# A change to a kernel

A Trainium2 kernel in raw Bass. Each change is traced through the code before it is run; then its result is given, and at the end why.

## The inputs

From the reference program:

~~~python
kernel_name = 'mk_pixart_seq_d4_seqx_r8_c75a26'
~~~

The reference program's inputs, by name, type and shape:

~~~text
x: float32 [16, 256, 128]
ctx_1024: float32 [16, 1601, 128]
cond_1024: float32 [16, 128]
L0_xcond_Wq: float32 [128, 128]
L0_xcond_bq: float32 [128]
L0_xcond_Wkv: float32 [128, 256]
L0_xcond_bkv: float32 [256]
L0_xcond_Wp: float32 [128, 128]
L0_xcond_bp: float32 [128]
L0_xcond_Wss_q: float32 [128, 256]
L0_xcond_bss_q: float32 [256]
L0_xcond_Wss_kv: float32 [128, 256]
L0_xcond_bss_kv: float32 [256]
L1_xcond_adaln_w: float32 [128, 768]
L1_xcond_adaln_b: float32 [768]
L1_xcond_qkv_w: float32 [128, 384]
L1_xcond_qkv_b: float32 [384]
L1_xcond_sa_proj_w: float32 [128, 128]
L1_xcond_sa_proj_b: float32 [128]
L1_xcond_q_w: float32 [128, 128]
L1_xcond_q_b: float32 [128]
L1_xcond_kv_w: float32 [128, 256]
L1_xcond_kv_b: float32 [256]
L1_xcond_ca_proj_w: float32 [128, 128]
L1_xcond_ca_proj_b: float32 [128]
L1_xcond_fc1_w: float32 [128, 512]
L1_xcond_fc1_b: float32 [512]
L1_xcond_fc2_w: float32 [512, 128]
L1_xcond_fc2_b: float32 [128]
L2_xcond_W_mod: float32 [128, 768]
L2_xcond_b_mod: float32 [768]
L2_xcond_W_qkv: float32 [128, 384]
L2_xcond_b_qkv: float32 [384]
L2_xcond_W_proj: float32 [128, 128]
L2_xcond_b_proj: float32 [128]
L2_xcond_W_qc: float32 [128, 128]
L2_xcond_b_qc: float32 [128]
L2_xcond_W_kvc: float32 [128, 256]
L2_xcond_b_kvc: float32 [256]
L2_xcond_W_cproj: float32 [128, 128]
L2_xcond_b_cproj: float32 [128]
L2_xcond_W_mlp1: float32 [128, 512]
L2_xcond_b_mlp1: float32 [512]
L2_xcond_W_mlp2: float32 [512, 128]
L2_xcond_b_mlp2: float32 [128]
L3_xcond_ln_gamma: float32 [128]
L3_xcond_ln_beta: float32 [128]
L3_xcond_Wq: float32 [128, 128]
L3_xcond_Wk: float32 [128, 128]
L3_xcond_Wv: float32 [128, 128]
L3_xcond_router_W: float32 [384, 3]
L3_xcond_router_b: float32 [3]
L3_xcond_e_w1: float32 [3, 384, 256]
L3_xcond_e_b1: float32 [3, 256]
L3_xcond_e_w2: float32 [3, 256, 128]
L3_xcond_e_b2: float32 [3, 128]
L3_xcond_gate_w1: float32 [384, 128]
L3_xcond_gate_b1: float32 [128]
L3_xcond_gate_w2: float32 [128, 128]
L3_xcond_gate_b2: float32 [128]
L3_xcond_out_w: float32 [128, 128]
L3_xcond_out_b: float32 [128]
~~~

## The kernel

This version passes the check below. Parts that the changes do not touch are left out, as marked.

~~~python
import numpy as np
import concourse.bass as bass
from concourse import mybir
from contextlib import ExitStack
B, N, D = 16, 256, 128
S = 1601
H, HD = 16, 8
G = 4
NG = H // G
R9 = 9 * HD
MR = 96
SCALE = float(HD) ** -0.5
MLPW = 4 * D
RH = 2 * D
E3 = 3
FULL = S // 128
LAST = S - FULL * 128
LN_EXP = "natural_log_exp_and_others"
CHUNKS = [(0, 401), (401, 400), (801, 400), (1201, 400)]
CROSS_TILES = [128] * FULL + [LAST]
SELF_TILES = [128, 128]
M_L0 = dict(scq=0, shq=1, sck=2, shk=3)
M_L1 = dict(sh_a=4, sc_a=5, g_a=6, sh_m=7, sc_m=8, g_m=9)
M_L2 = dict(sh_a=10, sc_a=11, g_a=12, sh_m=13, sc_m=14, g_m=15)
NMOD = 16
MOD_SCALES = (0, 2, 5, 8, 11, 14)
ATT = ["a0", "s1", "c1", "s2", "c2"]
MLP = ["m1", "m2"]
STATS = ["stats%d" % t for t in range(FULL + 1)]
NO_BANK = ["square", "norm", "ctx_scale", "ctx_norm"] + STATS
PHASES = ("a0", "s1", "c1", "m1", "s2", "c2", "m2", "l3")
def _columns():
    cols, at = {}, 0
    main = [("mean", D), ("pick", G), ("ident", D), ("eps5", 1), ("eps6", 1), ("one", 1)]
    for a in ATT:
        main += [(a + "wq", D), (a + "wk", D), (a + "wv", D), (a + "wp", NG * D), (a + "bv", NG),
# ... lines 37 to 42 left out
    last, at3 = {}, 0
# ... lines 44 to 46 left out
        last[name] = (at3, n)
        at3 += n
    return cols, at, last, at3
COLS, NW, COLS3, NW3 = _columns()
SPLIT3 = COLS3["wq"][0]
NWM = NMOD * D + NMOD + B
class Count:
    def __init__(self, start, per, batches):
        self.start, self.per, self.batches = dict(start), per, batches
    def at(self, name, b, k):
        return self.start.get(name, 0) + b * self.per[name] + k
    def after(self):
        return {n: self.start.get(n, 0) + self.batches * p for n, p in self.per.items()}
class Phase:
    def __init__(self, name, start, before):
        self.name, self.before = name, before
        self.cross = name in ("a0", "c1", "c2")
        self.raw = name == "c1"
        self.tiles = CROSS_TILES if self.cross else SELF_TILES
        self.nt = len(self.tiles)
        self.nk = sum(self.tiles)
        self.eps = "eps5" if name == "a0" else "eps6"
        self.mod = {"a0": (0, 1), "s1": (5, 4), "s2": (11, 10)}.get(name)
        self.kvmod = (2, 3) if name == "a0" else None
        self.gate = {"s1": 6, "s2": 12}.get(name)
        self.layer = ATT.index(name)
        self.nm = 2 * G * len(CHUNKS) if self.cross else G
        ctx = self.cross and not self.raw
        if self.cross:
            self.prep = ["mean", "square", "var", "norm", "q"]
            if ctx:
                self.prep += STATS + ["ctx_scale", "ctx_norm", "t0", "t1", "t2", "t3"]
            self.prep += ["k0", "k1", "k2", "k3", "v0", "v1", "v2", "v3"]
        else:
            self.prep = ["mean", "square", "var", "norm", "q", "v0"]
        units = 5 if self.cross else 2
        self.key_stores = [(3, 0, CHUNKS[2][0]), (5, CHUNKS[2][0], S - CHUNKS[2][0])] if self.cross else [(2, 0, N)]
        self.c = Count(start, dict(
            scores_full=2 * self.nt * NG, probs_full=2 * self.nt * NG, pv_done=self.nt * NG,
            heads_copied=NG, group_done=NG, inverse_ready=1, max_full=self.nm * NG, max_done=self.nm * NG,
            shift_step=2 * NG, shift_ready=NG, rows_full=2 * NG, rows_done=2 * NG, values_packed=NG,
            squared=1, rstd_done=1, unit_done=1, normed=1 if self.mod else 0,
            rest_done=units, mid_done=units, low_done=units,
            ctx_loaded=0 if not self.cross else (16 if self.raw else 32),
            stats_done=1 if ctx else 0, stats_read=FULL + 1 if ctx else 0, ctx_log=1 if ctx else 0,
            ctx_rstd=1 if ctx else 0, ctx_offset=1 if ctx else 0, ctx_normed=1 if ctx else 0,
            split_stored=16 + 16 * len(self.key_stores), stream_done=1 if self.gate is not None else 0,
            **{"packed_loaded%d" % g: 64 for g in range(NG)}), B)
        self.shift_tile = self.nt - 2 if self.cross else self.nt - 1
    def after(self):
        return self.c.after()
    def maximum_at(self, slot):
        t, n = slot
        spread = max(n - 2, 1)
        return [j for j in range(self.nm) if min(j * spread // self.nm, n - 1) == t]
    def prep_slots(self, host):
        if host.cross:
            at = dict(mean=0, square=1, var=2, norm=2, q=6, v0=34)
            if self.cross:
                at.update({n: 5 + j * 8 // 13 for j, n in enumerate(STATS)})
                at.update(ctx_scale=12, ctx_norm=12, t0=18, t1=19, k0=20, t2=21, k1=22, t3=24, k2=26, k3=30)
                at.update(v1=36, v2=38, v3=41)
        else:
            at = dict(mean=0, square=0, var=1, norm=1, q=2, v0=6)
            if self.cross:
                at.update({n: 1 for n in STATS})
                at.update(ctx_scale=2, ctx_norm=2, t0=3, t1=3, t2=3, t3=3,
                          k0=4, k1=4, k2=5, k3=5, v0=6, v1=6, v2=7, v3=7)
        return [(at[n], "prep", n) for n in sorted(self.prep, key=lambda n: at[n])]
class Element:
    def __init__(self, ph, b, prev, nxt, misc):
        self.ph, self.b, self.prev, self.nxt, self.misc = ph, b, prev, nxt, misc
        pieces = []
        if ph is None:
            if nxt:
                pieces += [(0, "prep", n) for n in nxt[0].prep]
            if prev:
                pieces += [(0, "post", n) for n in ("d", "e0", "e1", "y")]
        else:
            if prev:
                at = dict(d=3, e0=5, e1=8, y=10) if ph.cross else dict(d=1, e0=2, e1=3, y=4)
                pieces += [(at[n], "post", n) for n in at]
            if nxt:
                pieces += nxt[0].prep_slots(ph)
        self.pieces = sorted(pieces, key=lambda x: x[0])
        self.uses = [(role, n) for _, role, n in self.pieces if n not in NO_BANK]
        self.slots = 1 if ph is None else ph.nt * NG
    def owner(self, role):
        return {"post": self.prev, "prep": self.nxt}[role]
    def use(self, role, name):
        return self.misc + self.uses.index((role, name))
    def here(self, slot):
        found = [(r, n) for s, r, n in self.pieces if s == slot]
        return found[:1], found[1:]
def elements(ph, misc, chained, follows):
    last = B - 1
    out = {}
    out["before"] = None if chained else Element(None, None, None, (ph, 0), misc)
    misc += 0 if chained else len(out["before"].uses)
    out["first"] = Element(ph, 0, (chained, last) if chained else None, (ph, 1), misc)
    misc += len(out["first"].uses)
    n = len(Element(ph, 1, (ph, 0), (ph, 2), 0).uses)
    out["middle"] = lambda i, m=misc: Element(ph, i, (ph, i + -1), (ph, i + 1), m + (i + -1) * n)
    misc += (B - 2) * n
    out["last"] = Element(ph, last, (ph, last - 1), (follows, 0) if follows else None, misc)
    misc += len(out["last"].uses)
    out["after"] = None if follows else Element(None, None, (ph, last), None, misc)
    misc += 0 if follows else len(out["after"].uses)
    return out, misc
class MlpPhase:
    def __init__(self, name, start):
        self.name = name
        self.mod, self.gate = ((8, 7), 9) if name == "m1" else ((14, 13), 15)
        self.c = Count(start, dict(
            mlp_mean=1, mlp_centered=1, mlp_squared=1, mlp_var=1, mlp_log=1, mlp_rstd=1, mlp_unit=1, mlp_normed=1,
            mlp_hidden=4, mlp_act=4, mlp_out=1, mlp_gated=1, stream_done=1), B // 2)
    def after(self):
        return self.c.after()
class LastPhase:
    def __init__(self, start):
        self.start = dict(start)
        norms = dict.fromkeys("""l_mean l_centered l_squared l_var l_log l_rstd l_unit l_normed l_q l_qf l_k
            l_qk""".split(), 1)
        self.c0 = Count(dict(l_centered=1), norms, B // 2)
        one = dict.fromkeys("""l_query l_shift l_shift_high l_shift_low l_rows l_rowed l_heads l_sum l_recip l_spread
            l_weighed l_ev l_evidence l_logits l_logit l_lmax l_lsub l_lexp l_lsum l_lrec l_prob""".split(), 1)
        nt = len(CROSS_TILES)
        one.update(l_max=2 * len(CHUNKS), l_maxed=2 * len(CHUNKS), l_scores=nt, l_probs=nt, l_pv=nt, l_acc=nt, l_pb=2,
                   l_pbc=2)
        self.c = Count({}, one, B)
        two = dict.fromkeys("""l_biases l_g2 l_tanh l_gate l_out l_delta l_stream""".split(), 1)
        two.update(l_hidden=7, l_silu=7, l_expert=3, l_w=3, l_routed=3)
        self.c2 = Count({}, two, B // 2)
        self.tail = dict(sum=1, spread=3, ev=5, logits=7, pb0=10, pb1=12)
        self.maxima = {4 + j: j for j in range(2 * len(CHUNKS))}
    def run(self, engine, step, experts):
        step(0, 0, False, True)
        step(1, 1, True, True)
        with engine.Fori(1, B // 2 - 1) as i:
            step(i * 2, 0, True, True)
            experts(i + -1)
            step(i * 2 + 1, 1, True, True)
        step(B - 2, 0, True, True)
        experts(B // 2 - 2)
        step(B - 1, 1, True, False)
def build(nc, xT, ctxN, ctxT, wmod, wmain, w3, outT, phases):
    f32, bf16 = mybir.dt.float32, mybir.dt.bfloat16
    ALU, ACT, AX = mybir.AluOpType, mybir.ActivationFunctionType, mybir.AxisListType
    ds = bass.ds
    start = dict(probs_full=2, pv_done=2, heads_copied=2, mlp_centered=1, mlp_gated=1)
    start["misc_full"] = 0
    names = {}
    plan = []
    for name in phases:
        before = plan[-1] if plan and isinstance(plan[-1], Phase) else None
        plan.append(Phase(name, start, before) if name in ATT else
                    MlpPhase(name, start) if name in MLP else LastPhase(start))
# ... lines 204 to 206 left out
    for k, ph in enumerate(plan):
# ... lines 208 to 210 left out
        ph.misc_after = misc
# ... lines 212 to 214 left out
    with ctx:
        def sb(name, shape, dt):
            return ctx.enter_context(nc.sbuf_tensor(name, shape, dt))
        sems = {}
        def sem(name):
            if name not in sems:
                sems[name] = ctx.enter_context(nc.semaphore(name))
            return sems[name]
        def wait(eng, name, n):
            if not (isinstance(n, int) and n <= 0):
                eng.wait_ge(sem(name), n)
        X = sb("X", [D, B * N], f32)
        W = sb("W", [128, NW], f32)
        MODT = sb("MODT", [D, NMOD * B], f32)
        KP = [sb("KP%d" % g, [128, G * S], bf16) for g in range(NG)]
        QP = [sb("QP%d" % g, [128, G * N], bf16) for g in range(NG)]
        VA = [sb("VA%d" % k, [128, len(CROSS_TILES), G, HD + 1], f32) for k in range(2)]
        VN = sb("VN", [128, len(CROSS_TILES), D], f32)
        P = [sb("P%d" % k, [128, G * N], f32) for k in range(2)]
        CN = sb("CN", [128, len(CROSS_TILES), D], f32)
        CT = sb("CT", [D, len(CROSS_TILES) * 128], f32)
        KSF = sb("KSF", [D, 3 * S + 1], bf16)
        KS = KSF[:, 0:3 * S].rearrange("p (r k) -> p r k", r=3)
        QS = sb("QS", [D, 3, N], bf16)
        REST = sb("REST", [D, N + S], f32)
        RS = [sb("RS%d" % g, [128, N], f32) for g in range(NG)]
        ON = [sb("ON%d" % g, [128, N], f32) for g in range(NG)]
        REC = sb("REC", [128, N], f32)
        RDN = sb("RDN", [128, 2 * H], f32)
        RDX = sb("RDX", [128, 2 * NG * 128], f32)
        BPT = sb("BPT", [D, len(ATT)], f32)
        XU = sb("XU", [D, N], f32)
        XC = sb("XC", [D, 2 * N], f32)
        SQ = sb("SQ", [D, 2 * N], f32)
        LG = sb("LG", [D, 2 * N], f32)
        RSTD = sb("RSTD", [D, 2 * N], f32)
        XN = sb("XN", [D, 2 * N], f32)
        XM = sb("XM", [D, 2 * N], f32)
        ST = sb("ST", [128, len(CROSS_TILES), 6], f32)
        MV = sb("MV", [128, len(CROSS_TILES), 2], f32)
        CL = sb("CL", [128, len(CROSS_TILES)], f32)
        KVM = sb("KVM", [D, 2], f32)
        CR = sb("CR", [128, len(CROSS_TILES)], f32)
        CO = sb("CO", [128, len(CROSS_TILES)], f32)
        MX = sb("MX", [128, 2 * G, len(CHUNKS)], f32)
        NMF = sb("NMF", [128, 2 * G], f32)
        NMB = [sb("NMB%d" % k, [128, 2 * G, 2], bf16) for k in range(2)]
        XMA = sb("XMA", [D, B * N], f32)
        HM = [P[k][:, r * 2 * N:(r + 1) * 2 * N] for k in range(2) for r in range(2)]
        IDB = sb("IDB", [128, 128], bf16)
        bank = [ctx.enter_context(nc.psum_tensor("bank%d" % k, [128, 512], f32)) for k in range(8)]
        SC, OB, MB, MISC = bank[0:2], bank[2:4], bank[4:7], bank[7]
        scr_k = nc.dram_tensor("scr_k", [3 * HD, H, S], bf16, kind="Internal").ap()
        scr_ks = nc.dram_tensor("scr_ks", [3 * HD, H, N], bf16, kind="Internal").ap()
        scr_q = nc.dram_tensor("scr_q", [3, HD, H, N], bf16, kind="Internal").ap()
        def w(name, k=0, n=None):
            at, width = COLS[name]
            return W[:, at + k:at + (width if n is None else k + n)]
        def modcol(k, b):
            return MODT[:, ds(b + k * B, 1)]
        def xcols(b, n=N):
            return X[:, ds(b * N, n)]
        def wait_apart(eng, name, n):
            eng.wait_ge(sem(name), n)
            eng.sem_inc(sem("passed"), 1)
        def stream_ready(eng, ph):
            if ph is not None:
                wait(eng, "misc_free", ph.misc_after)
                wait(eng, "stream_done", ph.after().get("stream_done", 0))
        def before(ph):
            k = plan.index(ph)
            return plan[k - 1] if k else None
        WM = sb("WM", [D, NWM], f32)
        CND = sb("CND", [D, 3 * B], f32)
        W3A = KP[0][:, :].bitcast(f32)[:, 0:SPLIT3]
        W3B = KP[1][:, :].bitcast(f32)[:, 0:NW3 - SPLIT3]
        HID = [KP[2][:, :].bitcast(f32)[:, u * 2 * N:(u + 1) * 2 * N] for u in range(6)]
        T3 = KP[3][:, :].bitcast(f32)
        HID.append(T3[:, 0:2 * N])
        PB = T3[:, 2 * N:8 * N].rearrange("p (e q) -> p e q", e=E3)
        NX = T3[:, 8 * N:10 * N]
        EV = T3[:, 10 * N:12 * N]
        CTX_N = [CN, VN]
        CTX_T = [CT[:, :], KSF[:, :].bitcast(f32)]
        ACC = [SQ[:, r * N:(r + 1) * N] for r in range(2)]
        QKS = [REST[:, r * N:(r + 1) * N] for r in range(2)]
        OBS = REST[:, 2 * N:3 * N]
        QKA = W[:, COLS["a0wq"][0]:COLS["a0wq"][0] + B * N]
        ROW = [sb("ROW%d" % r, [2, N], bf16) for r in range(2)]
        ONE2 = sb("ONE2", [2, 128], bf16)
        EA = sb("EA", [D, 7 * B], f32)
        EAP = sb("EAP", [D, 7, 2], f32)
        RA = sb("RA", [D, B * E3], f32)
        HGB = sb("HGB", [D, 1], f32)
        RD = sb("RD", [128, 2], f32)
        LT = sb("LT", [128, 5, 2 * E3], f32)
        COND = WM[:, NMOD * (D + 1):NWM]
        def w3c(name, k=0, n=None):
            at, width = COLS3[name]
            src, at = (W3A, at) if at < SPLIT3 else (W3B, at - SPLIT3)
            return src[:, at + k:at + (width if n is None else k + n)]
        XCS, SQS = [XC[:, :], P[0][:, 0:2 * N]], [SQ[:, :], P[0][:, 2 * N:4 * N]]
        LGS, RSTDS = [LG[:, :], P[1][:, 0:2 * N]], [RSTD[:, :], P[1][:, 2 * N:4 * N]]
        XNS, XMS = [XN[:, :], REST[:, 0:2 * N]], [XM[:, :], REST[:, 2 * N:4 * N]]
        def mlp_tensor(pe, ph):
            at = ph.c.at
            stream_ready(pe, before(ph))
            with pe.Fori(0, B // 4) as q:
                pe.wait_ge(sem("mlp_centered"), at("mlp_centered", q * 2, 0))
                for k in range(2):
                    nc.tensor.matmul(bank[k][:, :], w("mean"), X[:, ds(q * 4 * N + k * 2 * N, 2 * N)], start=True,
                                     stop=True).then_inc(sem("mlp_mean"), 1)
                for k in range(2):
                    pe.wait_ge(sem("mlp_squared"), at("mlp_squared", q * 2, k + 1))
                    nc.tensor.matmul(bank[2 + k][:, :], w("mean"), SQS[k], start=True, stop=True).then_inc(
                        sem("mlp_var"), 1)
            with pe.Fori(0, B // 2) as i:
# ... lines 332 to 388 left out
        def last_pair(i):
            return isinstance(i, int) and i == B // 2 - 1
        def last_sync(sp, ph):
            at, at2 = ph.c.at, ph.c2.at
            def load(b, r):
                sp.dma_start(CTX_T[r][:, 0:S], ctxT[ds(b, 1)].rearrange("o d s -> (o d) s")).then_inc(
                    sem("l_ctxT%d" % r), 16)
                sp.dma_start(CTX_N[r][:, 0:FULL, :], ctxN[ds(b, 1), 0:FULL * 128, :].rearrange(
                    "o (t p) d -> (o p) t d", p=128)).then_inc(sem("l_ctx%d" % r), 16)
                sp.dma_start(CTX_N[r][0:LAST, FULL, :], ctxN[ds(b, 1), FULL * 128:S, :].rearrange(
                    "o p d -> (o p) d")).then_inc(sem("l_ctx%d" % r), 16)
            def store(i):
                sp.wait_ge(sem("l_stream"), at2("l_stream", i, 1))
                sp.dma_start(outT[:, ds(i * 2 * N, 2 * N)], X[:, ds(i * 2 * N, 2 * N)]).then_inc(
                    sem("out_stored"), 16)
# ... lines 404 to 418 left out
        def last_tensor(pe, ph):
# ... lines 420 to 430 left out
            def norms(q):
                at0 = ph.c0.at
                pe.wait_ge(sem("l_centered"), at0("l_centered", q * 2, 0))
                for k in range(2):
                    nc.tensor.matmul(bank[k][:, :], w("mean"), X[:, ds(q * 4 * N + k * 2 * N, 2 * N)], start=True,
                                     stop=True).then_inc(sem("l_mean"), 1)
                for name, after, first in (("l_var", "l_squared", 2), ("l_q", "l_normed", 4), ("l_k", "l_qf", 6)):
                    for k in range(2):
                        lhsT, rhs = {"l_var": (w("mean"), SQS[k]), "l_k": (w3c("wkT"), XMS[k]),
                                     "l_q": (w3c("wq"), XMA[:, ds(q * 4 * N + k * 2 * N, 2 * N)])}[name]
                        pe.wait_ge(sem(after), at0(after, q * 2, k + 1))
                        nc.tensor.matmul(bank[first + k][:, :], lhsT, rhs, start=True, stop=True).then_inc(
                            sem(name), 1)
            def maximum(b, r, j):
                if j == 0:
                    pe.wait_ge(sem("l_query"), at("l_query", b, 1))
                    pe.wait_ge(sem("l_ctxT%d" % r), (b - r) * 8 + 16)
                    wait(pe, "l_rowed", at("l_rowed", b, 0))
                else:
                    wait(pe, "l_maxed", at("l_maxed", b, j - len(MB) + 1))
                qt, (c0, n) = j // len(CHUNKS), CHUNKS[j % len(CHUNKS)]
                nc.tensor.matmul(MB[j % 3][:, 0:n], QKS[r][:, qt * 128:(qt + 1) * 128], CTX_T[r][:, c0:c0 + n],
                                 start=True, stop=True).then_inc(sem("l_max"), 1)
            def rows(b, r):
                pe.wait_ge(sem("l_shift_low"), at("l_shift_low", b, 1))
                for qt in range(2):
                    last = nc.tensor.matmul(MB[2][0:2, qt * 128:(qt + 1) * 128], NMB[r][:, qt, :], IDB[:, :],
                                            start=True, stop=True)
                last.then_inc(sem("l_rows"), 1)
# ... lines 460 to 556 left out
            def one(at, b, name, after, k, *args, **kw):
                act.wait_ge(sem(after), at(after, b, k))
                nc.scalar.activation(*args, **kw).then_inc(sem(name), 1)
            def norms(q):
                at0 = ph.c0.at
                for k in range(2):
                    one(at0, q * 2, "l_squared", "l_centered", k + 1, SQS[k], XCS[k], ACT.Square)
                for k in range(2):
                    one(at0, q * 2, "l_log", "l_var", k + 1, LGS[k], bank[2 + k][:, :], ACT.Ln, bias=w("eps5"))
                    one(at0, q * 2, "l_rstd", "l_log", k + 1, RSTDS[k], LGS[k], ACT.Exp, scale=-0.5)
                for k in range(2):
                    one(at0, q * 2, "l_qf", "l_q", k + 1, XMS[k], bank[4 + k][:, :], ACT.Copy)
            def row(b, r):
                one(at, b, "l_rowed", "l_rows", 1, ROW[r][:, :], MB[2][0:2, 0:N], ACT.Copy)
            def tail(b, r, t):
                half = slice(r * N, (r + 1) * N)
                if t == ph.tail["ev"]:
                    one(at, b, "l_evidence", "l_ev", 1, EV[:, half], MISC[:, 0:N], ACT.Copy)
                elif t == ph.tail["logits"]:
                    one(at, b, "l_lexp", "l_lsub", 1, LT[:, 2, :], LT[:, 1, :], ACT.Exp)
                elif t == ph.tail["pb0"]:
                    one(at, b, "l_pbc", "l_pb", 1, PB[:, 0:2, half], MISC[:, :].rearrange("p (e q) -> p e q", e=2),
                        ACT.Copy)
                elif t == ph.tail["pb1"]:
                    one(at, b, "l_pbc", "l_pb", 2, PB[:, 2, half], MISC[:, 0:N], ACT.Copy)
# ... lines 582 to 628 left out
                def after(name, k):
                    dve.wait_ge(sem(name), ph.c0.at(name, q * 2, k + 1))
# ... lines 631 to 645 left out
            def after_b(b, name, k=1):
                dve.wait_ge(sem(name), at(name, b, k))
            def query(b, r):
                nc.vector.tensor_scalar(QKS[r], QKA[:, ds(b * N, N)], 1.0, None, ALU.mult).then_inc(sem("l_query"), 1)
            def maximum(b, r, j):
                qt, c = j // len(CHUNKS), j % len(CHUNKS)
                after_b(b, "l_max", j + 1)
                nc.vector.tensor_reduce(MX[:, qt, c:c + 1], MB[j % 3][:, 0:CHUNKS[c][1]], AX.X, ALU.max).then_inc(
                    sem("l_maxed"), 1)
            def shifts(b, r):
                after_b(b, "l_maxed", 2 * len(CHUNKS))
                nc.vector.tensor_reduce(NMF[:, 0:2], MX[:, 0:2, :], AX.X, ALU.max, negate=True).then_inc(
                    sem("l_shift"), 1)
                after_b(b, "l_shift")
                nc.vector.tensor_copy(NMB[r][:, 0:2, 0], NMF[:, 0:2]).then_inc(sem("l_shift_high"), 1)
                after_b(b, "l_shift_high")
                nc.vector.tensor_tensor(NMB[r][:, 0:2, 1], NMF[:, 0:2], NMB[r][:, 0:2, 0], ALU.subtract).then_inc(
                    sem("l_shift_low"), 1)
            def tail(b, r, t):
                def after(name, k=1):
                    after_b(b, name, k)
# ... lines 667 to 754 left out
        def _(sp):
# ... lines 756 to 759 left out
            def prepare(el):
                ph, b = el.nxt
                at = ph.c.at
                if ph.cross:
                    wait(sp, "misc_full", el.misc)
                    if ph.raw:
# ... lines 766 to 778 left out
                sp.dma_start(scr_q.rearrange("a d h q -> (d h) a q"), QS[:, :, :]).then_inc(sem("split_stored"), 16)
                kscr = scr_k if ph.cross else scr_ks
                for made, k0, n in ph.key_stores:
                    sp.wait_ge(sem("low_done"), at("low_done", b, made))
                    sp.dma_start(kscr[:, :, k0:k0 + n].rearrange("(r d) h k -> (d h) r k", r=3),
                                 KS[:, :, k0:k0 + n]).then_inc(sem("split_stored"), 16)
                sp.wait_ge(sem("split_stored"), at("split_stored", b, ph.c.per["split_stored"]))
                for g in range(NG):
                    if el.ph is None:
                        sp.wait_ge(sem("packs_set"), 2)
                        stream_ready(sp, before(ph))
                    else:
                        sp.wait_ge(sem("scores_full"), el.ph.c.at("scores_full", el.b, 2 * el.ph.nt * (g + 1)))
                    sp.dma_start(KP[g][0:R9, 0:G * ph.nk], kscr[:, G * g:G * g + G, :].rearrange(
                        "r h k -> r (h k)").unsqueeze(0).to_broadcast([3, 3 * HD, G * ph.nk])).then_inc(
                        sem("packed_loaded%d" % g), 16)
# ... lines 795 to 819 left out
        def _(pe):
# ... lines 821 to 830 left out
            def piece(el, role, name):
# ... lines 832 to 835 left out
                wait(pe, "misc_free", use)
                if name == "mean":
                    if ph.before and ph.before.gate is not None:
                        pe.wait_ge(sem("stream_done"), ph.before.c.at("stream_done", b, 1))
                    last = nc.tensor.matmul(MISC[:, 0:N], w("mean"), xcols(b), start=True, stop=True)
                elif name == "var":
                    pe.wait_ge(sem("squared"), at("squared", b, 1))
                    last = nc.tensor.matmul(MISC[:, 0:N], w("mean"), SQ[:, 0:N], start=True, stop=True)
                elif name == "q":
                    done = "normed" if ph.mod else "unit_done"
                    pe.wait_ge(sem(done), at(done, b, 1))
                    last = nc.tensor.matmul(MISC[:, 0:N], w(ph.name + "wq"), XM[:, 0:N], start=True, stop=True)
                    if not ph.cross:
                        last = nc.tensor.matmul(MISC[:, N:2 * N], w(ph.name + "wk"), XM[:, 0:N], start=True, stop=True)
                elif name[0] == "t":
# ... lines 851 to 859 left out
                elif name[0] == "v":
                    src = CT if ph.cross else XM
                    for k, t in enumerate(range(4 * int(name[1]), min(4 * int(name[1]) + 4, ph.nt))):
                        kt = ph.tiles[t]
# ... lines 864 to 884 left out
            def scores(ph, b, g, t, half):
                at, kt = ph.c.at, ph.tiles[t]
                if t == 0:
                    pe.wait_ge(sem("rows_done"), at("rows_done", b, 2 * g + half + 1))
                pe.wait_ge(sem("probs_full"), at("probs_full", b, 2 * (g * ph.nt + t) + half - 1))
                for k in range(2):
                    h = 2 * half + k
                    c0 = h * ph.nk + t * 128
                    last = nc.tensor.matmul(SC[half][0:kt, k * N:(k + 1) * N], KP[g][:, c0:c0 + kt],
                                            QP[g][:, h * N:(h + 1) * N], start=True, stop=True)
                last.then_inc(sem("scores_full"), 1)
            def maximum(ph, b, g, j):
# ... lines 897 to 903 left out
                dst = MB[j % len(MB)]
                if ph.cross:
                    r, c = j // len(CHUNKS), j % len(CHUNKS)
                    h, qt, (c0, n) = r // 2, r % 2, CHUNKS[c]
                    last = nc.tensor.matmul(dst[:, 0:n], QP[g][0:MR, h * N + qt * 128:h * N + qt * 128 + 128],
                                            KP[g][0:MR, h * ph.nk + c0:h * ph.nk + c0 + n], start=True, stop=True)
                else:
                    for qt in range(2):
                        last = nc.tensor.matmul(dst[:, qt * N:(qt + 1) * N],
                                                QP[g][0:MR, j * N + qt * 128:j * N + qt * 128 + 128],
                                                KP[g][0:MR, j * ph.nk:(j + 1) * ph.nk], start=True, stop=True)
                last.then_inc(sem("max_full"), 1)
            def shift_rows(ph, b, g):
                pe.wait_ge(sem("shift_ready"), ph.c.at("shift_ready", b, g + 1))
                for half in range(2):
                    dst = MB[1 + half]
                    for r in range(4):
                        last = nc.tensor.matmul(dst[MR:MR + 2, r * 128:(r + 1) * 128], NMB[g % 2][:, 4 * half + r, :],
                                                IDB[:, :], start=True, stop=True)
                    last.then_inc(sem("rows_full"), 1)
            def head_values(ph, b, g, t):
                at, kt = ph.c.at, ph.tiles[t]
                if t == 0:
                    pe.wait_ge(sem("values_packed"), at("values_packed", b, g + 1))
                    pe.wait_ge(sem("heads_copied"), at("heads_copied", b, g - 1))
                pe.wait_ge(sem("probs_full"), at("probs_full", b, 2 * (g * ph.nt + t + 1)))
                for h in range(G):
                    last = nc.tensor.matmul(OB[g % 2][32 * h:32 * h + HD + 1, 0:N], VA[g % 2][0:kt, t, h, :],
                                            P[(g * ph.nt + t) % 2][0:kt, h * N:(h + 1) * N],
                                            start=(t == 0), stop=(t == ph.nt - 1))
                last.then_inc(sem("pv_done"), 1)
# ... lines 935 to 960 left out
            for ph in plan:
                if isinstance(ph, Phase):
                    if ph.el["before"]:
                        stream_ready(pe, before(ph))
                        for piece_ in sum(ph.el["before"].here(0), []):
                            piece(ph.el["before"], *piece_)
                        pe.wait_ge(sem("packs_set"), 2)
                        for j in range(ph.nm):
                            maximum(ph, 0, 0, j)
# ... lines 970 to 991 left out
        def _(act):
# ... lines 993 to 997 left out
            def piece(el, role, name):
                ph, b = el.owner(role)
                at = ph.c.at
                use = None if name in NO_BANK else el.use(role, name)
                if name == "square":
                    act.wait_ge(sem("misc_free"), el.use(role, "mean") + 1)
                    nc.scalar.activation(SQ[:, 0:N], XC[:, 0:N], ACT.Square).then_inc(sem("squared"), 1)
                elif name == "var":
                    act.wait_ge(sem("misc_full"), use + 1)
                    nc.scalar.activation(LG[:, 0:N], MISC[:, 0:N], ACT.Ln, bias=w(ph.eps)).then_inc(sem("misc_free"), 1)
                    act.wait_ge(sem("misc_free"), use + 1)
                    nc.scalar.activation(RSTD[:, 0:N], LG[:, 0:N], ACT.Exp, scale=-0.5).then_inc(sem("rstd_done"), 1)
                elif name == "ctx_scale":
                    act.wait_ge(sem("stats_done"), at("stats_done", b, 1))
                    nc.scalar.activation(CL[:, :], MV[:, :, 1], ACT.Ln, bias=w(ph.eps)).then_inc(sem("ctx_log"), 1)
                    act.wait_ge(sem("ctx_log"), at("ctx_log", b, 1))
                    nc.scalar.activation(CR[:, :], CL[:, :], ACT.Exp, scale=-0.5).then_inc(sem("ctx_rstd"), 1)
                elif name == "q" or name[0] == "k":
                    act.wait_ge(sem("misc_full"), use + 1)
                    if name == "q":
                        wait(act, "split_stored", at("split_stored", b, 0))
                        units = [("bq", 0, 0, N, QS[:, 0, :])]
                        if not ph.cross:
                            units.append(("bk", N, N, N, KS[:, 0, 0:N]))
                    else:
# ... lines 1023 to 1039 left out
                elif name[0] == "v":
                    j = int(name[1])
                    t0, n = 4 * j, min(4, ph.nt - 4 * j)
                    kt = ph.tiles[t0]
                    act.wait_ge(sem("misc_full"), use + 1)
                    if j == 0:
                        wait(act, "values_packed", at("values_packed", b, 0))
                    nc.scalar.copy(VN[0:kt, t0:t0 + n, :],
                                   MISC[0:kt, 0:n * D].rearrange("p (t d) -> p t d", d=D)).then_inc(
                        sem("misc_free"), 1)
            def exponentials(ph, b, g, t, half):
                at, kt, v = ph.c.at, ph.tiles[t], g * ph.nt + t
                act.wait_ge(sem("scores_full"), at("scores_full", b, 2 * v + half + 1))
                if half == 0:
                    act.wait_ge(sem("pv_done"), at("pv_done", b, v - 1))
                nc.scalar.activation(P[v % 2][0:kt, half * 2 * N:(half + 1) * 2 * N], SC[half][0:kt, :], ACT.Exp,
                                     scale=SCALE).then_inc(sem("probs_full"), 1)
            def copy_heads(ph, b, g):
                at = ph.c.at
                act.wait_ge(sem("pv_done"), at("pv_done", b, (g + 1) * ph.nt))
                wait(act, "group_done", at("group_done", b, g + 1 - NG))
                nc.scalar.copy(RS[g][:, :], OB[g % 2][:, 0:N]).then_inc(sem("heads_copied"), 1)
            def copy_rows(ph, b, g):
                for half in range(2):
                    act.wait_ge(sem("rows_full"), ph.c.at("rows_full", b, 2 * g + half + 1))
                    nc.scalar.copy(QP[g][MR:MR + 2, half * 2 * N:(half + 1) * 2 * N],
                                   MB[1 + half][MR:MR + 2, :]).then_inc(sem("rows_done"), 1)
            def element(el):
                ph, b = el.ph, el.b
                for g in range(NG):
                    ahead = (ph, b, g + 1) if g + 1 < NG else (*el.nxt, 0) if el.nxt else None
                    for t in range(ph.nt):
                        among, behind = el.here(g * ph.nt + t)
                        exponentials(ph, b, g, t, 0)
                        if not ph.cross:
                            for piece_ in among:
                                piece(el, *piece_)
                        exponentials(ph, b, g, t, 1)
                        if ph.cross:
                            for piece_ in among:
                                piece(el, *piece_)
                        if t == (1 if ph.cross else 0) and g:
                            copy_heads(ph, b, g - 1)
                        elif t == (1 if ph.cross else 0) and el.prev:
                            copy_heads(*el.prev, NG - 1)
                        if ahead and t == ph.shift_tile:
                            copy_rows(*ahead)
                        for piece_ in behind:
                            piece(el, *piece_)
            for ph in plan:
                if isinstance(ph, Phase):
                    if ph.el["before"]:
                        for piece_ in sum(ph.el["before"].here(0), []):
                            piece(ph.el["before"], *piece_)
                        act.wait_ge(sem("packs_set"), 2)
                        copy_rows(ph, 0, 0)
                    element(ph.el["first"])
                    with act.Fori(1, B - 1) as i:
                        element(ph.el["middle"](i))
                    element(ph.el["last"])
                    if ph.el["after"]:
                        copy_heads(ph, B - 1, NG - 1)
                elif isinstance(ph, MlpPhase):
                    mlp_scalar(act, ph)
                else:
                    last_scalar(act, ph)
        @block.vector
        def _(dve):
            nc.vector.memset(CN[:, FULL, :], 0.0)
            for k in range(2):
                nc.vector.memset(VA[k][:, :, :, :], 1.0)
            nc.vector.memset(VN[:, FULL, :], 0.0)
            for k in range(2):
                last = nc.vector.memset(OB[k][:, :], 0.0)
            last.then_inc(sem("cleared"), 1)
            for name in ("probs_full", "pv_done", "heads_copied"):
                dve.sem_inc(sem(name), 2)
            for name in ("mlp_centered", "mlp_gated", "l_centered"):
                dve.sem_inc(sem(name), 1)
            dve.wait_ge(sem("cond_exp"), 1)
            nc.vector.tensor_scalar_add(CND[:, B:2 * B], CND[:, 0:B], 1.0).then_inc(sem("cond_step"), 1)
            dve.wait_ge(sem("cond_step"), 1)
            nc.vector.reciprocal(CND[:, 0:B], CND[:, B:2 * B]).then_inc(sem("cond_step"), 1)
            dve.wait_ge(sem("cond_step"), 2)
            nc.vector.tensor_tensor(CND[:, 2 * B:3 * B], CND[:, 0:B], WM[:, NMOD * (D + 1):NWM], ALU.mult).then_inc(
                sem("cond_done"), 1)
            nc.vector.memset(KP[0][:, :], 0.0).then_inc(sem("keys_cleared"), 1)
            dve.wait_ge(sem("keys_cleared"), 1)
            nc.vector.memset(KP[0][MR:MR + 2, :], 1.0).then_inc(sem("packs_set"), 1)
            dve.wait_ge(sem("weights_loaded"), 16)
            nc.vector.tensor_copy(IDB[:, :], w("ident"))
            dve.wait_ge(sem("mod_full"), 1)
            nc.vector.tensor_tensor(MODT[:, :].rearrange("p (k b) -> p k b", b=B),
                                    MISC[:, 0:NMOD * B].rearrange("p (k b) -> p k b", b=B),
                                    WM[:, NMOD * D:NMOD * (D + 1)].unsqueeze(2).to_broadcast([D, NMOD, B]),
                                    ALU.add).then_inc(sem("cond_step"), 1)
            dve.wait_ge(sem("cond_step"), 3)
            for k in MOD_SCALES:
                last = nc.vector.tensor_scalar_add(MODT[:, k * B:(k + 1) * B], MODT[:, k * B:(k + 1) * B], 1.0)
            last.then_inc(sem("mod_done"), 1)
            dve.wait_ge(sem("mod_done"), 1)
            dve.wait_ge(sem("x_loaded"), 16)
            def piece(el, role, name):
                ph, b = el.owner(role)
                at = ph.c.at
                use = None if name in NO_BANK else el.use(role, name)
                if name == "mean":
                    dve.wait_ge(sem("misc_full"), use + 1)
                    nc.vector.tensor_tensor(XC[:, 0:N], xcols(b), MISC[:, 0:N], ALU.subtract).then_inc(
                        sem("misc_free"), 1)
                elif name == "norm":
                    dve.wait_ge(sem("rstd_done"), at("rstd_done", b, 1))
                    dst = XN if ph.mod else XM
                    nc.vector.tensor_tensor(dst[:, 0:N], XC[:, 0:N], RSTD[:, 0:N], ALU.mult).then_inc(
                        sem("unit_done"), 1)
                    if ph.mod:
                        dve.wait_ge(sem("unit_done"), at("unit_done", b, 1))
                        nc.vector.tensor_scalar(XM[:, 0:N], XN[:, 0:N], modcol(ph.mod[0], b), modcol(ph.mod[1], b),
                                                ALU.mult, ALU.add).then_inc(sem("normed"), 1)
                elif name[:5] == "stats":
                    t = int(name[5:])
                    if t == 0:
                        dve.wait_ge(sem("ctx_loaded"), at("ctx_loaded", b, 32))
                    nc.vector.bn_stats(ST[:, t, :], CN[:, t, :]).then_inc(sem("stats_read"), 1)
                    wait_apart(dve, "stats_read", at("stats_read", b, t + 1))
                    last = nc.vector.bn_aggr(MV[:, t, :], ST[:, t, :])
                    if t == FULL:
                        last.then_inc(sem("stats_done"), 1)
                elif name == "ctx_norm":
                    dve.wait_ge(sem("ctx_rstd"), at("ctx_rstd", b, 1))
                    if ph.kvmod:
                        nc.vector.tensor_scalar(KVM[:, :].unsqueeze(2),
                                                MODT[:, :].rearrange("p (k b) -> p k b", b=B)[
                                                    :, ph.kvmod[0]:ph.kvmod[0] + 2, ds(b, 1)],
                                                1.0, None, ALU.mult)
                    nc.vector.scalar_tensor_tensor(out=CO[:, :], in0=MV[:, :, 0], scalar=-1.0, in1=CR[:, :],
                                                   op0=ALU.mult, op1=ALU.mult).then_inc(sem("ctx_offset"), 1)
                elif name == "d":
                    dve.wait_ge(sem("misc_full"), use + 1)
                    nc.vector.reciprocal(RDN[:, :], MISC[:, 0:2 * H]).then_inc(sem("misc_free"), 1)
                    dve.wait_ge(sem("misc_free"), use + 1)
                    nc.vector.tensor_scalar(RDX[:, :].rearrange("p (h r) -> p h r", r=32),
                                            RDN[:, :].unsqueeze(2).to_broadcast([128, 2 * H, 32]), 1.0, None,
# ... lines 1183 to 1204 left out
            def maximum(ph, b, g, j):
                at = ph.c.at
                dve.wait_ge(sem("max_full"), at("max_full", b, g * ph.nm + j + 1))
                src = MB[j % len(MB)]
                if ph.cross:
                    r, c = j // len(CHUNKS), j % len(CHUNKS)
                    nc.vector.tensor_reduce(MX[:, r, c:c + 1], src[:, 0:CHUNKS[c][1]], AX.X, ALU.max).then_inc(
                        sem("max_done"), 1)
                else:
                    nc.vector.tensor_reduce(MX[:, 2 * j:2 * j + 2, 0], src[:, :].rearrange("p (t k) -> p t k", t=2),
                                            AX.X, ALU.max).then_inc(sem("max_done"), 1)
            def shifts(ph, b, g):
                at = ph.c.at
                dve.wait_ge(sem("max_done"), at("max_done", b, (g + 1) * ph.nm))
                parts = MX[:, :, :] if ph.cross else MX[:, :, 0:1]
                nc.vector.tensor_reduce(NMF[:, :], parts, AX.X, ALU.max, negate=True).then_inc(sem("shift_step"), 1)
                dve.wait_ge(sem("shift_step"), at("shift_step", b, 2 * g + 1))
                nc.vector.tensor_copy(NMB[g % 2][:, :, 0], NMF[:, :]).then_inc(sem("shift_step"), 1)
                dve.wait_ge(sem("shift_step"), at("shift_step", b, 2 * g + 2))
                nc.vector.tensor_tensor(NMB[g % 2][:, :, 1], NMF[:, :], NMB[g % 2][:, :, 0], ALU.subtract).then_inc(
                    sem("shift_ready"), 1)
            def element(el):
                ph, b = el.ph, el.b
                for g in range(NG):
                    ahead = (ph, b, g + 1) if g + 1 < NG else (*el.nxt, 0) if el.nxt else None
                    for t in range(ph.nt):
                        among, behind = el.here(g * ph.nt + t)
                        mine = ahead[0].maximum_at((t, ph.nt)) if ahead else []
                        third = -(-len(mine) // 3)
                        for j in mine[:third]:
                            maximum(*ahead, j)
                        if not ph.cross:
                            for piece_ in among:
                                piece(el, *piece_)
                        for j in mine[third:]:
                            maximum(*ahead, j)
                        if mine and mine[-1] == ahead[0].nm - 1:
                            shifts(*ahead)
                        for piece_ in (among if ph.cross else []) + behind:
                            piece(el, *piece_)
            for ph in plan:
                if isinstance(ph, Phase):
                    if ph.el["before"]:
                        for piece_ in sum(ph.el["before"].here(0), []):
                            piece(ph.el["before"], *piece_)
                        for j in range(ph.nm):
                            maximum(ph, 0, 0, j)
                        shifts(ph, 0, 0)
                    if ph is plan[0]:
                        dve.wait_ge(sem("bias_full"), 1)
                        for k, a in enumerate(ATT):
                            last = nc.vector.tensor_tensor(BPT[:, k:k + 1], bank[0][:, k:k + 1], w(a + "bp"), ALU.add)
                        last.then_inc(sem("bias_done"), 1)
                        dve.wait_ge(sem("bias_done"), 1)
                    element(ph.el["first"])
                    with dve.Fori(1, B - 1) as i:
                        element(ph.el["middle"](i))
                    element(ph.el["last"])
                    if ph.el["after"]:
                        for piece_ in sum(ph.el["after"].here(0), []):
                            piece(ph.el["after"], *piece_)
                elif isinstance(ph, MlpPhase):
                    mlp_vector(dve, ph)
                else:
                    last_vector(dve, ph)
        @block.gpsimd
        def _(pool):
            for g in range(NG):
                last = nc.gpsimd.memset(QP[g][:, :], 0.0)
                if g:
                    last = nc.gpsimd.memset(KP[g][:, :], 0.0)
            last.then_inc(sem("packs_cleared"), 1)
            pool.wait_ge(sem("packs_cleared"), 1)
            for g in range(1, NG):
                last = nc.gpsimd.memset(KP[g][MR:MR + 2, :], 1.0)
            last.then_inc(sem("ones_set"), 1)
            pool.wait_ge(sem("ones_set"), 1)
            pool.sem_inc(sem("packs_set"), 1)
            pool.wait_ge(sem("cleared"), 1)
            def piece(el, role, name):
                if role != "prep":
                    return
                ph, b = el.nxt
                at = ph.c.at
                if name == "ctx_norm":
                    wait_apart(pool, "ctx_offset", at("ctx_offset", b, 1))
                    for t in range(ph.nt):
                        last = nc.gpsimd.tensor_scalar(CN[:, t, :], CN[:, t, :], CR[:, t:t + 1], CO[:, t:t + 1],
                                                       ALU.mult, ALU.add)
                    last.then_inc(sem("ctx_normed"), 1)
                elif name == "q" or name[0] == "k":
                    units = [(QS, 0, N, 0)] if name == "q" else []
                    if name == "q" and not ph.cross:
                        units.append((KS, 0, N, N))
                    if name[0] == "k":
                        c0, n = CHUNKS[int(name[1])]
                        units.append((KS, c0, n, N + c0))
                    first = 0 if name == "q" else 1 + int(name[1])
                    pool.wait_ge(sem("misc_free"), el.use(role, name) + 1)
                    for k, (dst, c, n, r) in enumerate(units):
                        rest = REST[:, r:r + n]
                        nc.gpsimd.tensor_tensor(rest, rest, dst[:, 0, c:c + n], ALU.subtract).then_inc(
                            sem("rest_done"), 1)
                        wait_apart(pool, "rest_done", at("rest_done", b, first + k + 1))
                        nc.gpsimd.tensor_copy(dst[:, 1, c:c + n], rest).then_inc(sem("mid_done"), 1)
                        pool.wait_ge(sem("mid_done"), at("mid_done", b, first + k + 1))
                        nc.gpsimd.tensor_tensor(dst[:, 2, c:c + n], rest, dst[:, 1, c:c + n],
                                                ALU.subtract).then_inc(sem("low_done"), 1)
            def pack_values(prev, ph, b, g, el):
                at = ph.c.at
                if g == 0:
                    pool.wait_ge(sem("misc_free"), el.use("prep", "v3" if ph.cross else "v0") + 1)
                if g >= 2:
                    wait_apart(pool, "pv_done", at("pv_done", b, (g - 1) * ph.nt))
                elif prev:
                    wait_apart(pool, "pv_done", prev[0].c.at("pv_done", prev[1], (g + 3) * prev[0].nt))
                else:
                    stream_ready(pool, before(ph))
                nc.gpsimd.tensor_copy(
                    VA[g % 2][:, 0:ph.nt, :, 0:HD],
                    VN[:, 0:ph.nt, G * HD * g:G * HD * (g + 1)].rearrange("p t (h d) -> p t h d", d=HD)).then_inc(
                    sem("values_packed"), 1)
            def element(el):
                ph, b = el.ph, el.b
                for g in range(NG):
                    for t in range(ph.nt):
                        for piece_ in sum(el.here(g * ph.nt + t), []):
                            piece(el, *piece_)
                        if g < NG - 1 and t == 1:
                            pack_values(el.prev, ph, b, g + 1, el)
                if el.nxt:
                    pack_values((ph, b), *el.nxt, 0, el)
# ... lines 1337 to 1346 left out
def lay_out(a):
    f = np.float32
    def dh(m):
        return m.reshape(m.shape[:-1] + (H, HD)).swapaxes(-1, -2).reshape(m.shape)
    def col(v):
        return v.reshape(-1, D).T
    def row(v):
        return np.broadcast_to(v, (D, v.size))
    def strips(m):
        p = np.zeros((4, 32, NG, m.shape[1]), f)
        p[:, :HD] = m.reshape(NG, 4, HD, -1).transpose(1, 2, 0, 3)
        return p.reshape(128, -1)
    k = np.arange(128)
    main = {"mean": np.full((D, D), 1.0 / D, f), "ident": np.eye(D, dtype=f),
            "pick": (k[:, None] == 32 * np.arange(G)[None, :] + HD).astype(f),
            "eps5": np.full((D, 1), 1e-5, f), "eps6": np.full((D, 1), 1e-6, f), "one": np.ones((D, 1), f)}
    def attention(n, wq, bq, wk, bk, wv, bv, wp, bp):
        main.update({n + "wq": dh(wq), n + "wk": dh(wk), n + "wv": wv, n + "wp": strips(wp), n + "bv": strips(bv[:, None]),
                     n + "bq": col(dh(bq)), n + "bk": col(dh(bk)), n + "bp": col(bp)})
    l0, l1, l2, l3 = ({k[len(p):]: v for k, v in a.items() if k.startswith(p)}
# ... lines 1367 to 1376 left out
    for n, w1, b1, w2, b2 in (("m1", l1["fc1_w"], l1["fc1_b"], l1["fc2_w"], l1["fc2_b"]),
                              ("m2", l2["W_mlp1"], l2["b_mlp1"], l2["W_mlp2"], l2["b_mlp2"])):
        main.update({n + "w1": w1, n + "w2": w2.reshape(4, D, D).transpose(1, 0, 2).reshape(D, 4 * D),
                     n + "b1": col(b1), n + "b2": col(b2)})
    thirds = (3, D)
    last = {"wq": l3["Wq"], "wkT": l3["Wk"].T, "wv": l3["Wv"],
            "rw": l3["router_W"].reshape(3, D, E3).transpose(1, 0, 2),
            "ew1": l3["e_w1"].reshape((E3,) + thirds + (2, D)).transpose(2, 1, 0, 3, 4),
            "ew2": l3["e_w2"].reshape(E3, 2, D, D).transpose(2, 0, 1, 3),
            "gw1": l3["gate_w1"].reshape(thirds + (D,)).transpose(1, 0, 2), "gw2": l3["gate_w2"],
            "ow": l3["out_w"], "gamma": col(l3["ln_gamma"]), "beta": col(l3["ln_beta"]), "rb": row(l3["router_b"]),
# ... lines 1388 to 1399 left out
def kernel(**inputs):
# ... lines 1401 to 1406 left out
    aps = {n: nc.dram_tensor(n, v.shape, _mybir.dt.from_np(v.dtype), kind="ExternalInput").ap()
           for n, v in arrays.items()}
    out = nc.dram_tensor("out_t", (D, B * N), _mybir.dt.float32, kind="ExternalOutput").ap()
# ... lines 1410 to 1413 left out
~~~

## The check

Each version is built for the chip and then run in the instruction-level simulator with its race detector on. The run must end, and the outputs must be finite and agree with the reference within bounds. A version can fail by a data race, a semaphore race, a deadlock, NaN or inf, wrong values, a read of memory that it has not written, or a refusal by the build. The simulator fills memory that was never written with NaN and refuses most reads of bytes that still belong to an earlier tile. The race detector takes semaphore waits and drains, with what follows from them, as order. Queue order serves between TensorE's matmuls and transposes, except in the row-tile case below; on another engine it does not order a compute instruction's write after an earlier compute instruction's read, whatever the distance. It also counts as data races, when nothing orders them, two engines on one PSUM bank and 32-partition quadrant, reads included; two matmuls from different row tiles of one tiling mode into one bank and quadrant; and two Pool instructions in which different Q7 cores both read or both write the same 16 partitions, the cores being counted from each operand's start partition. A wait on an engine's compute instruction covers its earlier compute instructions. Most reads of SBUF or PSUM bytes last written under another tensor's name are refused, padding included.

## Change 1, to the kernel above

~~~diff
--- before.py
+++ after.py
@@ -101,16 +101,16 @@
         return [j for j in range(self.nm) if min(j * spread // self.nm, n - 1) == t]
     def prep_slots(self, host):
         if host.cross:
-            at = dict(mean=0, square=1, var=2, norm=2, q=6, v0=34)
+            at = dict(mean=0, square=1, var=2, norm=2, q=6, v0=36)
             if self.cross:
                 at.update({n: 5 + j * 8 // 13 for j, n in enumerate(STATS)})
-                at.update(ctx_scale=12, ctx_norm=12, t0=18, t1=19, k0=20, t2=21, k1=22, t3=24, k2=26, k3=30)
-                at.update(v1=36, v2=38, v3=41)
+                at.update(ctx_scale=12, ctx_norm=12, t0=18, t1=19, k0=20, k1=22, t2=23, t3=24, k2=26, k3=28)
+                at.update(v1=38, v2=40, v3=45)
         else:
-            at = dict(mean=0, square=0, var=1, norm=1, q=2, v0=6)
+            at = dict(mean=0, square=0, var=1, norm=1, q=2, v0=5)
             if self.cross:
                 at.update({n: 1 for n in STATS})
-                at.update(ctx_scale=2, ctx_norm=2, t0=3, t1=3, t2=3, t3=3,
+                at.update(ctx_scale=1, ctx_norm=2, t0=3, t1=3, t2=3, t3=3,
                           k0=4, k1=4, k2=5, k3=5, v0=6, v1=6, v2=7, v3=7)
         return [(at[n], "prep", n) for n in sorted(self.prep, key=lambda n: at[n])]
 class Element:
@@ -124,7 +124,7 @@
                 pieces += [(0, "post", n) for n in ("d", "e0", "e1", "y")]
         else:
             if prev:
-                at = dict(d=3, e0=5, e1=8, y=10) if ph.cross else dict(d=1, e0=2, e1=3, y=4)
+                at = dict(d=3, e0=5, e1=9, y=11) if ph.cross else dict(d=1, e0=3, e1=4, y=4)
                 pieces += [(at[n], "post", n) for n in at]
             if nxt:
                 pieces += nxt[0].prep_slots(ph)
@@ -1123,9 +1123,13 @@
             dve.wait_ge(sem("cond_step"), 2)
             nc.vector.tensor_tensor(CND[:, 2 * B:3 * B], CND[:, 0:B], WM[:, NMOD * (D + 1):NWM], ALU.mult).then_inc(
                 sem("cond_done"), 1)
-            nc.vector.memset(KP[0][:, :], 0.0).then_inc(sem("keys_cleared"), 1)
+            for g in range(2):
+                last = nc.vector.memset(KP[g][:, :], 0.0)
+            last.then_inc(sem("keys_cleared"), 1)
             dve.wait_ge(sem("keys_cleared"), 1)
-            nc.vector.memset(KP[0][MR:MR + 2, :], 1.0).then_inc(sem("packs_set"), 1)
+            for g in range(2):
+                last = nc.vector.memset(KP[g][MR:MR + 2, :], 1.0)
+            last.then_inc(sem("packs_set"), 1)
             dve.wait_ge(sem("weights_loaded"), 16)
             nc.vector.tensor_copy(IDB[:, :], w("ident"))
             dve.wait_ge(sem("mod_full"), 1)
@@ -1271,11 +1275,11 @@
         def _(pool):
             for g in range(NG):
                 last = nc.gpsimd.memset(QP[g][:, :], 0.0)
-                if g:
+                if g >= 2:
                     last = nc.gpsimd.memset(KP[g][:, :], 0.0)
             last.then_inc(sem("packs_cleared"), 1)
             pool.wait_ge(sem("packs_cleared"), 1)
-            for g in range(1, NG):
+            for g in range(2, NG):
                 last = nc.gpsimd.memset(KP[g][MR:MR + 2, :], 1.0)
             last.then_inc(sem("ones_set"), 1)
             pool.wait_ge(sem("ones_set"), 1)
~~~

### Trace

1. Inventory.
 - Hunk 1, cross host: v0 34→36, v1 36→38, v2 38→40, v3 41→45, t2 21→23 (now after k1=22), k3 30→28. Self host: v0 6→5, `ctx_scale` 2→1. Touches MISC order, CT, KS, REST, VN, CL/CR, and `misc_full`/`misc_free` indices.
 - Hunk 2: cross host e1 8→9, y 10→11. Self host e0 2→3, e1 3→4, y stays 4. Touches MISC, RS, ON, `group_done`.
 - Hunk 3: Vector clears KP[0] and KP[1] and sets rows 96:98 of both.
 - Hunk 4: Pool clears KP only for g>=2 and sets ones for 2 and 3.

2. KP set-up. Vector writes zeros into KP[0] and KP[1]; `last` is KP[1]'s memset and increments `keys_cleared`. A wait on it covers KP[0]'s memset, so both ones-writes come after both clears. `packs_set` rises on the second ones-write, covering the first. On Pool, g=0,1 memset only QP, g=2,3 memset QP and KP; `last` ends as KP[3]. `range(2, NG)` sets ones in 2 and 3, with `ones_set` on the last, then `sem_inc(packs_set)`. The total is still 2, and consumers ask for 2: `sp.wait_ge(sem("packs_set"), 2)` and the PE and ACT ones. No KP is left unwritten, none is written by two engines. The start partition is MR=96 as before, and a bf16 memset into SBUF is ordinary for Vector. W3B aliases KP[1] only in the last phase. Closed.

3. Does any increment or MISC index use a stale number? `use` is `self.misc + self.uses.index(...)`, computed from the sorted pieces, and every engine takes it from there. The number of uses per element is unchanged. Order changes therefore propagate to PE, ACT, Vector and Pool alike.

4. Cross host, k1 before t2. Each t piece appears to cover four tiles: t0 columns 0..511, t1 512..1023, t2 1024..1535, t3 1536..1600. k1 reads 401..800, inside t0 and t1. k2 at 26 reads 801..1200 and k3 at 28 reads 1201..1600, both after t3=24. `wait(pe, "misc_free", use)` makes every earlier MISC use evacuated, so t0 and t1 are in CT before k1. The body of the t and k branches on PE is left out; a wait there naming t2 cannot be excluded.

5. Unit numbering on Pool: `first = 1 + int(name[1])`, so k0..k3 give 1..4 after q. The order q,k0,k1,k2,k3 is kept, and `rest_done` counts match. Key stores need `low_done` 3 (q,k0,k1), columns 0..800, then 5. They match too.

6. Cross host, v pieces. ACT waits `values_packed` at (b,0) before v0 writes VN. The current element's last pack is Pool's at g=2,t=1, slot 27, needing `pv_done` for groups 0 and 1 (through slot 25). v0 at 36 is far behind. Pool's pack for the next element waits for `misc_free` of v3 at the end of slot 51; v3 at 45 precedes. Closed.

7. Cross host posts: MISC order is mean 0, var 2, d 3, e0 5, q 6, e1 9, y 11, the same sequence as before. `copy_heads` of group 0 is at slot 14, g=1 at 27; all of e0 and e1 are earlier. Closed.

8. Self host, v0=5. ACT at slot 5, between halves, waits `values_packed` for all packs of the current element. Pool issues pack 3 at g=2,t=1, which is slot 5, and waits `pv_done` (3-1)*2=4 in the element, the value matmuls of slots 0..3. Those need exponentials up to slot 3, already issued by ACT. Pool has no v piece to block it. Heads for g=1,t=0 need count g-1=0 in the element, supplied by ACT in slot 0. No cycle.

9. Self host, e0=3. Could ACT block on it? ACT slot 2 (g=1,t=0) runs exp(2,0), q, exp(2,1), then `copy_heads(ph,b,0)`, which waits `group_done` at (b,-3), i.e. group 0 of the previous element. That increment is in the left-out Vector lines, presumably in e0, which is now slot 3. So ACT stops in slot 2 until PE and Vector reach e0 in slot 3.
 - Vector slot 2: maxima of group 2 all fall at t=0 (spread 1, `j // 4` is 0). They need PE only, and then shifts. For a cross next, `ctx_norm` at slot 2 waits `ctx_rstd`. With `ctx_scale` at 2 it would be behind copy_heads on ACT and would close a cycle; the move to 1 puts it before. No block.
 - PE up to slot 3: scores(3,half) needs `probs_full` real count 2*3+half-1, i.e. exp(2,half), which ACT issued before stopping. The value matmul of slot 2 needs exp(2,1), also issued. Only scores(4,0) or values(3) ahead of the piece would need exp(3,·) and hang. PE's `element` is left out, so its placement is unseen.

10. `ctx_scale` at slot 1: ACT waits `stats_done`. Vector at slot 1 runs d, maxima (none at t=1), norm, stats. norm needs ACT's var, which sorts before `ctx_scale` on ACT. d needs head copies made by ACT in slot 0. stats needs `ctx_loaded`, driven by sync and not by ACT slot 1 on the printed lines. No cycle. CL and CR are then complete before `ctx_norm`, through `ctx_rstd`.

11. Self host slot 4: e1 is among, y behind. Vector does two maxima, e1, the other maxima and shifts, then y. y's need for all groups is met by e1 earlier in the same stream. ACT's copy_heads for g=1 at slot 4 needs group 1 (e0, slot 3); g=2 at slot 6 needs e1. Then v0 at slot 5 needs MISC freed from y at 4. With a cross next, slot 4 is e1,y,k0,k1, and with `c2` next t0..t3 at slot 3 follow e0. ACT's k0 and k1 sit behind its copy_heads(1), whose producer e0 is already done. Closed.

12. q now precedes e0 in MISC order. q reads XM after `unit_done`/`normed`, and nothing from e0; RDX written by d stays until e0 and e1 and is next written by the following element's d. MISC turns are separated by `misc_free`. No race visible.

13. Weighing. Memory hand-over in KP closes with `packs_set` 2. The riskiest change is e0 at slot 3 with ACT held in slot 2 on `group_done`; printed waits let PE reach it unless it looks ahead past exp(2), and `ctx_scale` moved to 1 removes the visible cycle. A hang is the leading alternative. The forecast is a pass.

Verdict before the run: it passes the check (chance of passing: 75 in 100).

### Result

The version passed the check.

## Why change 1 passed

A near version deadlocked:

~~~text
DeadlockException: Deadlock detected!
simulate(): machine quiescent with 11 timeline(s) still parked — deadlock:
  Core 0: DVE waits for ACT, ACT waits for DVE.
  The program has branches, so an instruction said to be still to come may never run.
  Core 0: DVE is stuck at I-23110 (TensorScalarPtr, kernel.py:1179): ctx_rstd (Sem194) is 16 and must be >= 17. ACT I-17458 (Activation, kernel.py:1014) would add 1, but comes 2 instructions after I-17454, where ACT is stuck; 2 more instructions would add to it.
[cut]
~~~

From that version to this one:

~~~diff
--- before.py
+++ after.py
@@ -111,5 +111,5 @@
             if self.cross:
                 at.update({n: 1 for n in STATS})
-                at.update(ctx_scale=2, ctx_norm=2, t0=3, t1=3, t2=3, t3=3,
+                at.update(ctx_scale=1, ctx_norm=2, t0=3, t1=3, t2=3, t3=3,
                           k0=4, k1=4, k2=5, k3=5, v0=6, v1=6, v2=7, v3=7)
         return [(at[n], "prep", n) for n in sorted(self.prep, key=lambda n: at[n])]
~~~

The tightest place is an `s2` element that prepares `c2` (`c1` is raw and has no `ctx_scale`). In slot 2 of that host, ACT takes the first piece, `q`, between the exponentials, then calls `copy_heads(ph, b, g - 1)`, and only then runs the remaining pieces. `copy_heads` waits for `group_done` of the previous element's group 0. The Vector lines that raise it are left out; e0, now at slot 3, is the likely one.

In the near version `ctx_scale=2` is one of those remaining pieces. Vector stops in slot 2 at `ctx_norm`, at `dve.wait_ge(sem("ctx_rstd"), ...)`, ahead of slot 3, while ACT stays in `copy_heads`. The message fits: `ctx_rstd` is 16, the total from `a0`, and must reach 17. The ACT instruction I-17458 that would add 1 comes 2 after I-17454, where ACT is stuck. That matches copy, `Ln`, `Exp`, though the message does not name I-17454's source line.

With `ctx_scale=1` the `Ln` and `Exp` are issued in slot 1, where `t == 0` is false and no `copy_heads` runs. Vector passes `ctx_norm` and reaches e0. Before the change e0 stood at slot 2, and post pieces sort first, so `ctx_scale=2` was safe there. The rule comes from the code and the message: each engine meets its waits in issue order.

On a chip. No chip run of this version is shown, and a pass in the simulator leaves that open.

The trace in hindsight. The forecast was right. Step 9 decided it: ACT held in slot 2 on `group_done`, e0 at slot 3, and `ctx_scale` moved ahead of `copy_heads`. That is the cycle the near version ran into. Its "cross next" means `c2` here, since `c1` prepares no context norm.

Step 9's link from e0 to `group_done` rested on left-out Vector lines and was marked as presumed. PE's slot placement in step 9, and the t and k branches in step 4, were also unseen. The pass settles these doubts for the simulator: PE does not look ahead into a hang, and no printed or unseen wait makes k1 before t2 deadlock or give wrong values.

To carry over. When a piece that frees another engine's wait is moved to a later slot, list what each engine issues between its old and new place, and check that no producer the other engine needs sits behind that wait. Include the order within a slot, since some pieces run before `copy_heads` and some after.
